# A change to a kernel

A Trainium2 kernel in raw Bass. Each change is traced through the code before it is run; then its result is given, and at the end why.

## The inputs

The reference program's inputs, by name, type and shape:

~~~text
x: float32 [8, 128, 512]
ctx_4096: float32 [8, 128, 512]
g_xattn: float32 [2]
g_ffn: float32 [2]
L0_xattn_Wq: float32 [512, 4096]
L0_xattn_Wk: float32 [512, 1024]
L0_xattn_Wv: float32 [512, 1024]
L0_xattn_Wo: float32 [4096, 512]
L0_xattn_q_norm_w: float32 [128]
L0_xattn_k_norm_w: float32 [128]
L0_ffn_w_gate: float32 [1376, 512]
L0_ffn_w_up: float32 [1376, 512]
L0_ffn_w_down: float32 [512, 1376]
L1_ffn_router_w: float32 [512, 16]
L1_ffn_router_b: float32 [16]
L1_ffn_router_bias: float32 [16]
L1_ffn_ew1: float32 [16, 512, 128]
L1_ffn_eb1: float32 [16, 128]
L1_ffn_ew2: float32 [16, 512, 128]
L1_ffn_eb2: float32 [16, 128]
L1_ffn_ew3: float32 [16, 128, 512]
L1_ffn_eb3: float32 [16, 512]
L1_ffn_sw1: float32 [512, 256]
L1_ffn_sb1: float32 [256]
L1_ffn_sw2: float32 [512, 256]
L1_ffn_sb2: float32 [256]
L1_ffn_sw3: float32 [256, 512]
L1_ffn_sb3: float32 [512]
~~~

## The kernel

This version passes the check below. Parts that the changes do not touch are left out, as marked.

~~~python
from contextlib import ExitStack
import concourse.bass as bass
from concourse import mybir
F32 = mybir.dt.float32
F32R = mybir.dt.float32r
ALU = mybir.AluOpType
ACT = mybir.ActivationFunctionType
AX = mybir.AxisListType
BF16 = mybir.dt.bfloat16
I32 = mybir.dt.int32
I8 = mybir.dt.int8
U32 = mybir.dt.uint32
P = 128
D = 512
KC = D // P
NB = 8
G = 8
R = 4
PAIRS = NB // 2
# ... lines 20 to 27 left out
E = 16
EG = 4
TOP = 2
SHARED = 2
BLOCKS = NB * TOP
TILES = BLOCKS + E - 1
TL = 32
# ... lines 35 to 37 left out
CTX_SCALE = float(P) ** -0.5
# ... lines 39 to 44 stand in the diff
        def sb(name, shape, dt=F32):
            return top.enter_context(nc.sbuf_tensor(name, shape, dt))
        def sem(name):
            return top.enter_context(nc.semaphore(name))
        x_sb = sb("x_sb", [P, NB, D])
        ident = sb("ident", [P, P])
# ... lines 51 to 55 left out
        ln_mv = [sb(f"ln_mv{i}", [P, NB, 2]) for i in range(2)]
# ... lines 57 to 59 left out
        router_wr = sb("router_wr", [P, KC, E])
        router_wh = sb("router_wh", [P, KC, E], F32R)
# ... lines 62 to 67 left out
        pos_row = sb("pos_row", [P, P])
# ... lines 69 to 76 left out
        sel = sb("sel", [P, P])
        sel_t = sb("sel_t", [P, TL + 2], F32R)
# ... lines 79 to 81 left out
        place_id = sb("place_id", [P, TOP * NB])
        start = nc.sbuf_base
        at = [start]
        def put(name, shape, dt=F32):
            size = 4
            for n in shape[1:]:
                size *= n
            t = nc.alloc_sbuf_tensor_at(name, shape, dt, offset=at[0])
            at[0] += -(-size // 32) * 32
            return t
# ... lines 92 to 117 left out
        here = at[0]
        ctx_raw = put("ctx_raw", [P, KC, NB * P])
        at[0] = here
# ... lines 121 to 124 left out
        at[0] = start
# ... lines 126 to 139 left out
        tr_end, at[0] = at[0], tr_at
        twice = put("twice", [P, 2, 2 * D], I32)
        whole = put("whole", [P, 2, 2 * D], I8)
        at[0] = tr_end
        stage_at = at[0]
        at[0] = stage_at - NB * P * 4
        gate_t = put("gate_t", [P, NB * P], F32R)
        at[0] = gu_at
        s_raw = put("s_raw", [P, SHARED, EW])
        at[0] = gu_at - 2 * EW * 4
        weights_at = at[0]
        y_back = put("y_back", [P, NB, TOP * D])
        at[0] = stage_at
# ... lines 153 to 168 stand in the diff
        at[0] += 2 * D * 4 + 2 * D * 4
        bias_t = put("bias_t", [P, EW // 2], F32R)
        inner_at = at[0]
        expert_0_at = inner_at + SHARED * 2 * D * 4
        at[0] = start
        x_cols = put("x_cols", [P, BLOCKS * D])
        at[0] = start + 8 * D * 4
        s_rows = put("s_rows", [P, 4, D])
        moved = [(expert_0_at - weights_at) // 4, (expert_1_at - weights_at) // 4]
        at[0] = weights_at
        weights = put("weights", [P, max(moved) + EW])
        at[0] = inner_at
        iq = put("iq", [P, CH, NB * P], F32R)
        silu_gate = put("silu_gate", [P, 2, D])
        at[0] = inner_at
        at[0] = gu_at + SHARED * EW * 4
        e12_hi = put("e12_hi", [P, 2, 2 * KC, P], F32R)
        e12_lo = put("e12_lo", [P, 2, 2 * KC, P], F32R)
        at[0] = inner_at + 2 * SHARED * 2 * D * 4
# ... lines 188 to 190 left out
        e_h = put("e_h", [P, 2, D])
        h_hi = put("h_hi", [P, SHARED, 2, D], F32R)
        h_lo = put("h_lo", [P, SHARED, 2, D], F32R)
        logits_t = put("logits_t", [E, 2, 4 * P])
        here = at[0]
        at[0] = inner_at
        block_w = put("block_w", [P, 2, 2 * D])
        at[0] = inner_at + 2 * SHARED * 2 * D * 4
        y_rows = put("y_rows", [P, 2, D])
        at[0] = e_h_at + 2 * D * 4
        diagonal = put("diagonal", [P, len(PE_TILES) * TOP, P])
        at[0] = here
        r_score, r_masked, r_work, r_rest, r_both, slot = (
            put(n, [P, NB, E]) for n in ("r_score", "r_masked", "r_work", "r_rest", "r_both", "slot"))
        here = at[0]
# ... lines 206 to 223 stand in the diff
        g_silu = put("g_silu", [P, 2, P])
        g_ht = put("g_ht", [P, 2, P])
        bank = [top.enter_context(nc.psum_tensor(f"bank{i}", [P, 512], F32)) for i in range(8)]
        ln_rows = [first_rows, moe_rows]
# ... lines 228 to 235 left out
        x_loaded = [sem(f"x_loaded{i}") for i in range(PAIRS)]
# ... lines 237 to 240 left out
        ctx_loaded = [sem(f"ctx_loaded{i}") for i in range(PAIRS)]
# ... lines 242 to 247 left out
        ln_transposed = [sem(f"ln_transposed{i}") for i in range(2)]
        ln_hi_ready = [sem(f"ln_hi_ready{i}") for i in range(2)]
        ln_lo_ready = [sem(f"ln_lo_ready{i}") for i in range(2)]
# ... lines 251 to 272 left out
        s_loaded = sem("s_loaded")
# ... lines 274 to 282 stand in the diff
        x_rows_turned, x_cols_ready = sem("x_rows_turned"), sem("x_cols_ready")
        g_done, g_silu_ready, g_ht_ready = sem("g_done"), sem("g_silu_ready"), sem("g_ht_ready")
        block_w_ready = sem("block_w_ready")
# ... lines 286 to 292 stand in the diff
        wd_hi_ready = sem("wd_hi_ready")
# ... lines 294 to 306 left out
        context_done = sem("context_done")
# ... lines 308 to 315 stand in the diff
        e_lo_ready = sem("e_lo_ready")
# ... lines 317 to 319 left out
        h_hi_ready = sem("h_hi_ready")
        h_lo_ready = sem("h_lo_ready")
# ... lines 322 to 334 stand in the diff
            return eng.matmul(out_ap, a_hi, b_hi, start=False, stop=stop)
        def ln_bank(s, i):
            if s == 0 and NB // 2 <= i < NB:
                return bank[i - 2]
            return bank[6 + i % 2] if s == 0 and NB <= i < 2 * NB else bank[2 * s + i % 2]
        shared_order = ((0, 0), (1, 0), (0, 1), (1, 1))
# ... lines 341 to 366 left out
        def _(sp):
# ... lines 368 to 373 left out
            def load_group(g):
                first = isinstance(g, int)
# ... lines 376 to 436 left out
            def load_weights(first, last):
                for e in range(first, last):
                    at_w = moved[e] if e < 2 else e * EW
                    sp.dma_start(weights[:, at_w:at_w + EW], r_w[e, :, :]).then_inc(weights_loaded, 16)
# ... lines 441 to 449 left out
            load_weights(0, 1)
            load_weights(7, 14)
            sp.wait_ge(x2_ready, 2 * NB)
# ... lines 453 to 469 stand in the diff
            sp.wait_ge(stored, 16 * NB)
        @block.gpsimd
        def _(pool):
            pool.memset(ident[:, :], 0.0).then_inc(consts_ready, 1)
# ... lines 474 to 479 left out
            def routing_maps():
# ... lines 481 to 490 left out
                pool.memset(first_step[:, E:E + 1], float(TL)).then_inc(maps_ready, 1)
# ... lines 492 to 494 left out
                pool.memset(sel[:, :], 0.0).then_inc(maps_ready, 1)
# ... lines 496 to 571 left out
            def gu_low(c, j, width):
                pool.wait_ge(gu_hi_ready, c + 1)
                pool.tensor_tensor(gu_lo[:, j, :, :, 0:width].rearrange("p a c n -> p (a c) n"),
                                   gu_raw[:, j, :, :, 0:width].rearrange("p a c n -> p (a c) n"),
                                   gu_hi[:, j, :, :, 0:width].bitcast(F32).rearrange("p a c n -> p (a c) n"),
                                   ALU.subtract).then_inc(gu_lo_ready, 1)
            def wd_low(c, j, width):
                pool.wait_ge(wd_hi_ready, c + 1)
                dst = bass.ds(c, 1)
                pool.tensor_tensor(wd_lo[0:width, dst, :].rearrange("p a n -> p (a n)"), wd_raw[0:width, j, :],
                                   wd_hi[0:width, dst, :].rearrange("p a n -> p (a n)").bitcast(F32),
                                   ALU.subtract).then_inc(wd_lo_ready, 1)
# ... lines 584 to 591 left out
            for t in range(3, NB):
# ... lines 593 to 601 stand in the diff
                                   e12_hi[:, e, :, :].bitcast(F32).rearrange("p c n -> p (c n)"),
                                   ALU.subtract).then_inc(e_lo_ready, 1)
            def outer_low(e):
                pool.wait_ge(e_hi_ready, SHARED + e + 1)
                pool.tensor_tensor(e3_lo[:, e, :], s_raw[:, e, 2 * D:EW], e3_hi[:, e, :].bitcast(F32),
                                   ALU.subtract).then_inc(e_lo_ready, 1)
# ... lines 608 to 615 left out
            def hidden_low(n):
                pool.wait_ge(h_hi_ready, n + 1)
                e, half = shared_order[n]
                pool.tensor_tensor(h_lo[:, e, half, :], e_h[:, n % 2, :], h_hi[:, e, half, :].bitcast(F32),
                                   ALU.subtract).then_inc(h_lo_ready, 1)
# ... lines 621 to 623 left out
            pool.wait_ge(ln_transposed[0], 3 * NB)
            pool.memset(first_rows[:, :, :], 0.0).then_inc(gate_step, 1)
# ... lines 626 to 632 stand in the diff
            pool.wait_ge(gate_step, 4)
# ... lines 634 to 643 stand in the diff
                    .then_inc(x_rows_loaded[j % 4], 16)
            def scatter(j):
                pool.wait_ge(y_rows_ready, j + 1)
                pool.indirect_dma_start(y_dram[:, :], bass.IndirectOffsetOnAxis(ap=place_i[:, j:j + 1], axis=0),
                                        y_rows[:, j % 2, :], None, bounds_check=TOP * NB * P - 1, oob_is_err=False)\
                    .then_inc(y_stored[j % 2], 16)
            for j in range(4):
                gather(j)
            pool.wait_ge(tokens_ready, 2)
# ... lines 653 to 658 left out
        def _(act):
            def ln_high(i, dst, s=0):
                act.wait_ge(ln_transposed[s], i + 1)
                act.activation(dst, ln_bank(s, i)[:, :].rearrange("p (c n) -> p c n", c=KC), ACT.Copy)\
                   .then_inc(ln_hi_ready[s], 1)
            def wkv_high(g):
                act.wait_ge(wkv_loaded, g * 16 + 16)
                act.wait_ge(kv_done, g * (2 * PAIRS))
                act.activation(wkv_hi[:, :, :], wkv_raw[:, :, :], ACT.Copy).then_inc(wkv_hi_ready, 1)
            def wq_high(g):
                act.wait_ge(wq_loaded, g * 16 + 16)
                act.wait_ge(q_done, g * (2 * PAIRS))
                for h in range(R):
                    cols = slice(h * HD, h * HD + HD)
                    act.activation(wq_hi[:, :, cols], wq_raw[:, :, cols], ACT.Copy).then_inc(wq_hi_ready, 1)
            def wo_high(g):
                act.wait_ge(wo_loaded, g * 16 + 16)
                act.wait_ge(y_done, g * NB)
                for h in range(R):
                    act.activation(wo_hi[:, h, :], wo_raw[:, h, :], ACT.Copy).then_inc(wo_hi_ready, 1)
# ... lines 679 to 826 left out
            def outer_high(e):
                act.activation(e3_hi[:, e, :], s_raw[:, e, 2 * D:EW], ACT.Copy).then_inc(e_hi_ready, 1)
            def silu_of(n):
                e, half = shared_order[n]
                act.wait_ge(h_done, 2 * n + 1)
                if n >= 2:
                    act.wait_ge(h_lo_ready, n - 1)
                act.activation(e_h[:, n % 2, :], inner_bank(n, 0)[:, :], ACT.Silu, bias=b12[:, e, 0:1]).then_inc(silu_ready, 1)
            def hidden_high(n):
                e, half = shared_order[n]
                act.wait_ge(h_ready, n + 1)
                act.activation(h_hi[:, e, half, :], e_h[:, n % 2, :], ACT.Copy).then_inc(h_hi_ready, 1)
            def shared_rows(t):
                act.wait_ge(e_done, t + 1)
# ... lines 841 to 847 stand in the diff
# ... lines 848 to 859 left out
            def copy_logits(half):
                act.wait_ge(router_done, half + 1)
                act.activation(logits_t[:, half, :], route_bank[half][0:E, :], ACT.Copy).then_inc(logits_copied, 1)
            for s in range(NB + 3):
# ... lines 864 to 869 left out
# ... lines 870 to 876 stand in the diff
                        act.wait_ge(context_done, s - 1)
                    act.activation(sim[:, :], bank[6][:, 0:P], ACT.Exp, bias=sim_bias[:, :], scale=CTX_SCALE,
                                   accum_out=sim_sum[:, :]).then_inc(sim_exp, 1)
# ... lines 880 to 895 left out
            act.activation(gate_rows_of[:, :, 0:2, 0:E].bitcast(F32R),
                           gate_rows_of[:, :, 2, 0:E].unsqueeze(2).broadcast_to([P, NB, 2, E]), ACT.Copy)\
               .then_inc(gate_step, 1)
            hidden_high(2)
# ... lines 900 to 907 stand in the diff
# ... lines 908 to 910 left out
# ... lines 911 to 917 stand in the diff
# ... lines 918 to 924 left out
            def take_y(j):
                act.wait_ge(r_done, j + 1)
                if j >= 2:
                    act.wait_ge(y_stored[j % 2], 16 * (j // 2))
                act.activation(y_rows[:, j % 2, :], bank[6 + j % 2][:, :], ACT.Copy).then_inc(y_rows_ready, 1)
# ... lines 930 to 932 left out
            for j in range(TILES):
                if j + 1 < TILES:
                    routed_silu(j + 1)
# ... lines 936 to 941 stand in the diff
                act.wait_ge(sum_copied, n + 1)
                act.dma_start(out[t, :, :], x_sb[:, t, :]).then_inc(stored, 16)
        @block.vector
        def _(dve):
            def ln_stats_of(i, t, s=0):
                dve.bn_stats(ln_stats[s][:, i % NB, :], x_sb[:, t, :]).then_inc(ln_stat[s], 1)
                dve.wait_ge(ln_stat[s], 3 * i + 1)
                dve.bn_aggr(ln_mv[s][:, i % NB, :], ln_stats[s][:, i % NB, :]).then_inc(ln_stat[s], 1)
                dve.wait_ge(ln_stat[s], 3 * i + 2)
                dve.tensor_scalar(ln_var[s][:, i % NB, :], ln_mv[s][:, i % NB, 1:2], LN_EPS, None, ALU.add)\
# ... lines 952 to 962 stand in the diff
                dve.tensor_tensor(lo, ln_bank(s, i)[:, :].rearrange("p (c n) -> p c n", c=KC), hi.bitcast(F32),
                                  ALU.subtract).then_inc(ln_lo_ready[s], 1)
# ... lines 965 to 970 left out
            def k_norm(pair):
# ... lines 972 to 974 left out
                for i in range(4):
                    dve.tensor_tensor_reduce(k_junk[:, i, :], k_rows[:, i, :], k_rows[:, i, :], 1.0 / HD, 0.0, ALU.mult,
                                             ALU.add, k_ss[:, i:i + 1]).then_inc(k_ss_ready, 1)
                dve.wait_ge(k_ss_ready, pair * 4 + 4)
                dve.tensor_scalar(k_var[:, :], k_ss[:, :], RMS_EPS, None, ALU.add).then_inc(k_var_ready, 1)
# ... lines 980 to 1202 left out
            def step(ins):
                steps[0] += 1
                ins.then_inc(router_step, 1)
                dve.wait_ge(router_step, steps[0])
# ... lines 1207 to 1282 left out
            def router_choice():
                step(dve.tensor_scalar(r_low[:, :, :], r_above[:, :, :], EG_KEPT - 0.5, LOW, ALU.is_gt, ALU.mult))
                step(dve.tensor_tensor(by_group(r_masked), by_group(r_score), spread(r_low[:, :, :], E // EG), ALU.add))
                first_of_largest(r_masked[:, :, :], E, r_work[:, :, :], r_pick[:, 0, :, :], pick_order[:, 0:NB])
                step(dve.scalar_tensor_tensor(out=r_rest[:, :, :], in0=r_pick[:, 0, :, :], scalar=LOW,
# ... lines 1288 to 1299 stand in the diff
                                              in1=pos_row[:, 0:E], op0=ALU.min, op1=ALU.add))
                step(dve.tensor_scalar(sel_from[:, :], first_step[:, 0:E], token_id[:, 0:1], None, ALU.is_le))
                for col in (0, 32):
                    dve.scalar_tensor_tensor(out=sel[:, col:col + E], in0=first_step[:, 1:E + 1], scalar=token_id[:, 0:1],
                                             in1=sel_from[:, :], op0=ALU.is_gt, op1=ALU.mult).then_inc(sel_step, 1)
            def places():
                step(dve.tensor_tensor(slot[:, :, :], start_slot[:, :].unsqueeze(1).broadcast_to([P, NB, E]),
                                       bank[6][:, 0:NB * E].rearrange("p (t e) -> p t e", e=E), ALU.add))
                step(dve.tensor_tensor(r_mult[:, :, :, :], r_pick[:, :, :, :],
                                       slot[:, :, :].unsqueeze(1).broadcast_to([P, TOP, NB, E]), ALU.mult))
                step(dve.tensor_reduce(dest[:, :].rearrange("p (c t) -> p c t", c=TOP), r_mult[:, :, :, :], AX.X, ALU.add))
                step(dve.tensor_scalar(dest_block[:, :], dest[:, :], 0.5 - P / 2, 1.0 / P, ALU.add, ALU.mult))
# ... lines 1312 to 1348 stand in the diff
                step(dve.tensor_tensor(r_mult[:, :, :, :], r_pick[:, :, :, :],
                                       gates[:, :, :].unsqueeze(1).broadcast_to([P, TOP, NB, E]), ALU.mult))
                step(dve.tensor_reduce(slot_gates[:, :].rearrange("p (c t) -> p c t", c=TOP), r_mult[:, :, :, :], AX.X,
                                       ALU.add))
            def hidden(n):
                e, half = shared_order[n]
                dve.wait_ge(silu_ready, n + 1)
# ... lines 1356 to 1365 stand in the diff
            def routed_hidden(j):
# ... lines 1367 to 1369 left out
                dve.scalar_tensor_tensor(out=g_ht[:, j % 2, :], in0=bank[j % 2][:, P:2 * P], scalar=block_b[:, 1, j:j + 1],
                                         in1=g_silu[:, j % 2, :], op0=ALU.add, op1=ALU.mult).then_inc(g_ht_ready, 1)
            def take_weights(j):
# ... lines 1373 to 1378 left out
                at_w = dve.value_load(offset_i[0:1, j:j + 1], min_val=0, max_val=max(moved))
# ... lines 1380 to 1386 stand in the diff
                dve.wait_ge(e_done, NB)
                for t in PE_TILES:
                    for c in range(TOP):
                        col = c * NB + t
                        dve.tensor_scalar(diagonal[:, PE_TILES.index(t) * TOP + c, :], ident[:, :],
# ... lines 1392 to 1399 stand in the diff
            take_logits(0)
# ... lines 1401 to 1403 left out
            router_groups()
# ... lines 1405 to 1419 stand in the diff
                routed_hidden(j)
                if j + 2 < TILES:
# ... lines 1422 to 1431 left out
        def _(pe):
            pe.wait_ge(consts_ready, 6)
# ... lines 1434 to 1440 stand in the diff
                half = i // 2
# ... lines 1442 to 1465 left out
            def kv_half(g, p, half):
                pair = g * PAIRS + p
                first = isinstance(pair, int) and pair == 0 and half == 0
                if half == 0:
                    if p == 0:
                        pe.wait_ge(wkv_lo_ready, 1 if first else 2 * g + 2)
# ... lines 1472 to 1635 left out
            pe.wait_ge(ln_lo_ready[0], NB + NB // 2)
# ... lines 1637 to 1664 left out
            def context(t):
# ... lines 1666 to 1669 left out
                pe.matmul(bank[7][:, :], sim[:, :], ctx_rows[:, t % 2, :], start=True, stop=True)\
# ... lines 1671 to 1677 stand in the diff
                    pe.wait_ge(silu_ready, 1)
# ... lines 1679 to 1689 left out
            def inner_part(n, i, chunks=range(KC)):
                e, half = shared_order[n]
                if i == 0 and 0 in chunks:
                    pe.wait_ge(e_lo_ready, e + 1)
                    if n >= 2:
                        pe.wait_ge(h_ready, n - 1)
                tok = slice(half * D, half * D + D)
                for k in chunks:
                    mm = three(pe, inner_bank(n, i)[:, :], e12_hi[:, e, i * KC + k, :], e12_lo[:, e, i * KC + k, :],
                               xt_hi[:, k, tok], xt_lo[:, k, tok], k == 0, k == KC - 1)
                if KC - 1 in chunks:
                    mm.then_inc(h_done, 1)
            def outer(t):
                half, tok = t // 4, slice(t % 4 * P, t % 4 * P + P)
                if t % 4 == 0:
                    pe.wait_ge(e_lo_ready, 2 * SHARED)
                    pe.wait_ge(h_lo_ready, 2 * half + 2)
# ... lines 1707 to 1713 stand in the diff
                if t < 2:
                    pe.wait_ge(gate_step, 8)
                pe.matmul(bank[4 + t % 2][:, :], gate_t[:, t * P:t * P + P], bias_t[:, 2 * P:EW // 2],
                          start=False, stop=True).then_inc(e_done, 1)
            def turn_gates():
# ... lines 1719 to 1721 left out
                for t in range(NB):
# ... lines 1723 to 1729 stand in the diff
                for back in range(1, NB + 1):
# ... lines 1731 to 1749 stand in the diff
                pe.matmul(bank[6][0:1, 0:TL], expert_at[0:E, :], sel_t[0:E, 0:TL].bitcast(F32), start=True,
                          stop=True)
                pe.matmul(bank[6][0:1, TL:2 * TL], block_at[0:E, 0:1], sel_t[0:E, 0:TL].bitcast(F32), start=True,
# ... lines 1753 to 1758 stand in the diff
                    pe.wait_ge(x_cols_ready, j - 1)
                else:
                    pe.wait_ge(h_ready, 2 * SHARED)
                for c in range(KC):
                    mm = pe.transpose(bank[2 + j % 2][:, c * P:c * P + P], x_rows[:, j % 4, c * P:c * P + P], ident[:, :])
                mm.then_inc(x_rows_turned, 1)
            def routed_inner(j):
                if j < BLOCKS:
# ... lines 1767 to 1791 left out
            for s in range(NB + 2):
# ... lines 1793 to 1810 left out
                if s == NB - 1:
                    pe.wait_ge(down_cut, 4 * (NB - 1) + 2)
                    inner_part(0, 0, range(0, 2))
                if s == NB:
# ... lines 1815 to 1838 stand in the diff
            pe.wait_ge(logits_ready, 2)
# ... lines 1840 to 1853 stand in the diff
            def load_offset(j):
                at_weights.append(pe.value_load(offset_i[0:1, j:j + 1], min_val=0, max_val=max(moved)))
                at_cols.append(pe.value_load(offset_i[0:1, TL + j:TL + j + 1], min_val=0, max_val=min(j, BLOCKS - 1) * D))
# ... lines 1857 to 1862 left out
            for j in range(TILES):
# ... lines 1864 to 1868 left out
                if j + 4 < TILES:
# ... lines 1870 to 1879 stand in the diff
                mm.then_inc(summed, 1)
def kernel(**inputs):
# ... lines 1882 to 1924 left out
    rows_dram = nc.dram_tensor("rows_dram", (NB * P, D), F32, kind="Internal").ap()
    y_dram = nc.dram_tensor("y_dram", (TOP * NB * P, D), F32, kind="Internal").ap()
    build(nc, rows_dram=rows_dram, y_dram=y_dram, out=out, **args)
    r = run_bass_kernel_spmd(nc, [arrays], core_ids=[0])
    return r.results[0]["out"]
~~~

## The check

Each version is built for the chip and then run in the instruction-level simulator with its race detector on. The run must end, and the outputs must be finite and agree with the reference within bounds. A version can fail by a data race, a semaphore race, a deadlock, NaN or inf, wrong values, a read of memory that it has not written, or a refusal by the build. The simulator fills memory that was never written with NaN and refuses most reads of bytes that still belong to an earlier tile.

## Change 1, to the kernel above

~~~diff
--- before.py
+++ after.py
@@ -39,6 +39,7 @@
 LOW = -3.0e38
 EG_KEPT = 2
 PE_TILES = (2, 5)
+LOADS = ((0, 1), (1, 1), (2, 2), (4, 2), (6, 1), (7, 1))
 def build(nc, x, ctx, ctx_t, g_xattn, g_ffn, wq, wkv, wo, q_w, k_w, w_gate, w_up, w_down, router_w, router_b,
           router_bias, s_w, s_b12, r_w, e_b, rows_dram, y_dram, out):
     with ExitStack() as top:
@@ -153,16 +154,12 @@
         ctx_rows = put("ctx_rows", [P, 2, D])
         ctx_cols = put("ctx_cols", [P, 2, KC, P])
         q3 = put("q3", [P, KC, P])
-        sim = put("sim", [P, P])
         rows_at = at[0]
         bias_raw = put("bias_raw", [P, EW // 2])
         at[0] = rows_at
-        moe_rows = put("moe_rows", [P, 2, D])
-        sim_max, sim_bias = put("sim_max", [P, 1]), put("sim_bias", [P, 1])
-        sim_sum, sim_inv = put("sim_sum", [P, 1]), put("sim_inv", [P, 1])
+        moe_rows = put("moe_rows", [P, 3, D])
         at[0] = stage_at
         at_pos = put("at_pos", [P, TOP * NB, P], F32R)
-        at_token = put("at_token", [P, TOP * NB, BLOCKS + TL], F32R)
         at[0] = stage_at
         x_rows = put("x_rows", [P, 4, D])
         expert_1_at = at[0]
@@ -206,18 +203,24 @@
         at[0] = here - 5 * NB * E * 4
         at_block = put("at_block", [P, TOP * NB, BLOCKS])
         at[0] = here
+        sim = put("sim", [P, P])
+        at[0] = here
         r_pick = put("r_pick", [P, TOP, NB, E])
         r_mult = put("r_mult", [P, TOP, NB, E])
         r_gmax, r_above, r_low = (put(n, [P, NB, EG]) for n in ("r_gmax", "r_above", "r_low"))
         r_over, r_same = (put(n, [P, NB, EG, EG]) for n in ("r_over", "r_same"))
         r_stat = put("r_stat", [P, NB])
         pick_order = put("pick_order", [P, TOP * NB])
+        sim_max, sim_bias = put("sim_max", [P, 1]), put("sim_bias", [P, 1])
+        sim_sum, sim_inv = put("sim_sum", [P, 1]), put("sim_inv", [P, 1])
+        at[0] -= 4 * 32
         start_slot, start_block, sel_from = (put(n, [P, E]) for n in ("start_slot", "start_block", "sel_from"))
         first_step = put("first_step", [P, E + 1])
         slots_before = put("slots_before", [P, E, E])
         dest, dest_block, dest_pos, dest_step = (put(n, [P, TOP * NB]) for n in ("dest", "dest_block", "dest_pos",
                                                                                  "dest_step"))
-        at[0] = expert_1_at + 4 * D * 2
+        at[0] = inner_at
+        at_token = put("at_token", [P, TOP * NB, BLOCKS + TL], F32R)
         at_step = put("at_step", [P, TOP * NB, TL])
         at[0] = e_h_at
         block_b = put("block_b", [P, 2, TL])
@@ -274,9 +277,9 @@
         weights_loaded = sem("weights_loaded")
         bias_step = sem("bias_step")
         diagonal_ready, summed, sum_copied = sem("diagonal_ready"), sem("summed"), sem("sum_copied")
-        rows_stored = [sem(f"rows_stored{i}") for i in range(2)]
+        rows_stored = [sem(f"rows_stored{i}") for i in range(3)]
         maps_ready = sem("maps_ready")
-        chosen_ready, ranks_done, sel_step = (sem(n) for n in ("chosen_ready", "ranks_done", "sel_step"))
+        rank_step, sel_step = (sem(n) for n in ("rank_step", "sel_step"))
         offset_ready = sem("offset_ready")
         places_ready, tokens_done, tokens_ready = sem("places_ready"), sem("tokens_done"), sem("tokens_ready")
         x_rows_loaded = [sem(f"x_rows_loaded{i}") for i in range(4)]
@@ -286,7 +289,7 @@
         gate_step = sem("gate_step")
         r_done, y_rows_ready = sem("r_done"), sem("y_rows_ready")
         y_stored = [sem(f"y_stored{i}") for i in range(2)]
-        y_loaded = [sem(f"y_loaded{i}") for i in range(PAIRS)]
+        y_loaded = [sem(f"y_loaded{i}") for i in range(len(LOADS))]
         r_added = sem("r_added")
         gu_hi_ready = sem("gu_hi_ready")
         gu_lo_ready = sem("gu_lo_ready")
@@ -308,8 +311,7 @@
         x3_ready = sem("x3_ready")
         router_done = sem("router_done")
         logits_ready = sem("logits_ready")
-        router_w_hi = sem("router_w_hi")
-        router_w_ready = sem("router_w_ready")
+        router_w_step = sem("router_w_step")
         router_step = sem("router_step")
         router_exp = sem("router_exp")
         e_hi_ready = sem("e_hi_ready")
@@ -322,13 +324,25 @@
         e_done = sem("e_done")
         e_rows_ready = sem("e_rows_ready")
         e_added = sem("e_added")
-        e_direct = sem("e_direct")
         logits_copied = sem("logits_copied")
         logits_turned = sem("logits_turned")
         moe_small_loaded = sem("moe_small_loaded")
         silu_gate_ready = [sem(f"silu_gate_ready{i}") for i in range(2)]
         inter_ready = [sem(f"inter_ready{i}") for i in range(2)]
         dve_tiles = [t for t in range(NB) if t not in PE_TILES]
+        def rows_are_stored(eng):
+            for i in range(3):
+                eng.wait_ge(rows_stored[i], 16 * len(range(i, NB, 3)))
+        def load_y(eng, some):
+            for i in range(2):
+                eng.wait_ge(y_stored[i], 16 * ((TILES + 1 - i) // 2))
+            for n in some:
+                t, count = LOADS[n]
+                eng.dma_start(y_back[:, t:t + count, :],
+                              y_dram[t * TOP * P:(t + count) * TOP * P, :].rearrange("(t p c) n -> p t (c n)", t=count, c=TOP))\
+                   .then_inc(y_loaded[n], 16)
+        def load_of(t):
+            return max(n for n, (first, _) in enumerate(LOADS) if first <= t)
         def three(eng, out_ap, a_hi, a_lo, b_hi, b_lo, start, stop):
             eng.matmul(out_ap, a_lo, b_hi, start=start, stop=False)
             eng.matmul(out_ap, a_hi, b_lo, start=False, stop=False)
@@ -453,17 +467,12 @@
             load_weights(14, E)
             sp.wait_ge(e_lo_ready, 2 * SHARED)
             load_weights(2, 4)
+            sp.wait_ge(ln_transposed[1], NB)
+            rows_are_stored(sp)
+            load_weights(1, 2)
             sp.wait_ge(h_done, 4 * SHARED)
             load_weights(4, 7)
-            sp.wait_ge(tokens_done, 1)
-            load_weights(1, 2)
-            for i in range(2):
-                sp.wait_ge(y_stored[i], 16 * ((TILES + 1 - i) // 2))
-            for t in range(NB):
-                if t >= 4:
-                    sp.wait_ge(y_loaded[t % 4], 16)
-                sp.dma_start(y_back[:, t, :], y_dram[t * TOP * P:(t + 1) * TOP * P, :].rearrange("(p c) n -> p (c n)", c=TOP))\
-                  .then_inc(y_loaded[t % 4], 16)
+            load_y(sp, range(0, len(LOADS), 2))
             for n, t in enumerate(dve_tiles):
                 sp.wait_ge(r_added, TOP * (n + 1))
                 sp.dma_start(out[t, :, :], x_sb[:, t, :]).then_inc(stored, 16)
@@ -593,9 +602,9 @@
                 ln_root(NB + t)
             wd_low(0, 0, P)
             chunks(pool, next_low)
-            pool.wait_ge(router_w_hi, 1)
+            pool.wait_ge(router_w_step, 1)
             pool.tensor_tensor(router_wl[:, :, :], router_wr[:, :, :], router_wh[:, :, :].bitcast(F32),
-                               ALU.subtract).then_inc(router_w_ready, 1)
+                               ALU.subtract).then_inc(router_w_step, 1)
             def inner_low(e):
                 pool.wait_ge(e_hi_ready, e + 1)
                 pool.tensor_tensor(e12_lo[:, e, :, :].rearrange("p c n -> p (c n)"), s_raw[:, e, 0:2 * D],
@@ -626,7 +635,7 @@
             pool.wait_ge(gate_step, 1)
             pool.memset(gate_rows_of[:, :, 0:2, E:SELF], 1.0).then_inc(gate_step, 1)
             hidden_low(1)
-            pool.wait_ge(chosen_ready, 1)
+            pool.wait_ge(rank_step, 1)
             pool.wait_ge(gate_step, 2)
             pool.tensor_tensor(gate_rows_of[:, :, 2, 0:E], chosen_b[:, 0:NB, :], r_score[:, :, :], ALU.mult)\
                 .then_inc(gate_step, 1)
@@ -634,10 +643,8 @@
             pool.tensor_tensor(gate_rows_of[:, :, 2, 0:E], gate_rows_of[:, :, 2, 0:E], gate_rows_of[:, :, 0, 0:E],
                                ALU.subtract).then_inc(gate_step, 1)
             hidden_low(2)
-            hidden_low(3)
             pool.wait_ge(tokens_ready, 1)
-            for i in range(2):
-                pool.wait_ge(rows_stored[i], 8 * NB)
+            rows_are_stored(pool)
             def gather(j):
                 pool.indirect_dma_start(x_rows[:, j % 4, :], None, rows_dram[:, :],
                                         bass.IndirectOffsetOnAxis(ap=token_i[:, j:j + 1], axis=0))\
@@ -841,7 +848,7 @@
                 act.activation(s_rows[:, t, :], bank[4 + t % 2][:, :], ACT.Copy, scale=gate_rows[:, 3:4])\
                    .then_inc(e_rows_ready, 1)
             act.wait_ge(moe_small_loaded, 16 * 7)
-            act.activation(router_wh[:, :, :], router_wr[:, :, :], ACT.Copy).then_inc(router_w_hi, 1)
+            act.activation(router_wh[:, :, :], router_wr[:, :, :], ACT.Copy).then_inc(router_w_step, 1)
             act.activation(bias_t[:, :], bias_raw[:, :], ACT.Copy).then_inc(bias_step, 1)
             def down_whole(t):
                 cols = slice(t % 2 * D, t % 2 * D + D)
@@ -870,7 +877,7 @@
                 if 0 <= s - 3 < NB:
                     t = s - 3
                     ln_high(t, xt_hi[:, :, t * P:t * P + P], 1)
-                    act.dma_start(rows_dram[t * P:t * P + P, :], moe_rows[:, t % 2, :]).then_inc(rows_stored[t % 2], 16)
+                    act.dma_start(rows_dram[t * P:t * P + P, :], moe_rows[:, t % 3, :]).then_inc(rows_stored[t % 3], 16)
                 if 0 <= s - 1 < NB:
                     act.wait_ge(sim_bias_ready, s)
                     if s >= 2:
@@ -900,8 +907,7 @@
             for half in range(2):
                 act.wait_ge(gate_step, 6)
                 act.activation(gate_t[:, half * D:half * D + D], bank[half][:, :], ACT.Copy).then_inc(gate_step, 1)
-            for i in range(2):
-                act.wait_ge(rows_stored[i], 8 * NB)
+            rows_are_stored(act)
             shared_rows(0)
             shared_rows(1)
             silu_of(3)
@@ -911,7 +917,7 @@
             def take_x_cols(j):
                 act.wait_ge(x_rows_turned, j + 1)
                 if j == 8:
-                    act.wait_ge(e_added, 4)
+                    act.wait_ge(e_added, NB)
                 act.activation(x_cols[:, j * D:j * D + D], bank[2 + j % 2][:, :], ACT.Copy)\
                    .then_inc(x_cols_ready, 1)
             def routed_silu(j):
@@ -936,6 +942,7 @@
                 if j + 2 < BLOCKS:
                     take_x_cols(j + 2)
                 take_y(j)
+            load_y(act, range(1, len(LOADS), 2))
             for n, t in enumerate(PE_TILES):
                 act.wait_ge(summed, n + 1)
                 act.activation(x_sb[:, t, :], bank[n][:, :], ACT.Copy).then_inc(sum_copied, 1)
@@ -952,11 +959,12 @@
                    .then_inc(ln_stat[s], 1)
             def ln_rows_of(i, t, s=0):
                 dve.wait_ge(ln_rstd_ready[s], i + 1)
-                if i >= 2:
-                    dve.wait_ge(ln_transposed[s], i - 1)
+                ring = 2 if s == 0 else 3
+                if i >= ring:
+                    dve.wait_ge(ln_transposed[s], i + 1 - ring)
                     if s == 1:
-                        dve.wait_ge(rows_stored[i % 2], 16 * (i // 2))
-                dve.tensor_scalar(ln_rows[s][:, i % 2, :], x_sb[:, t, :], ln_mv[s][:, i % NB, 0:1],
+                        dve.wait_ge(rows_stored[i % 3], 16 * (i // 3))
+                dve.tensor_scalar(ln_rows[s][:, i % ring, :], x_sb[:, t, :], ln_mv[s][:, i % NB, 0:1],
                                   ln_rstd[s][:, i % NB, :], ALU.subtract, ALU.mult).then_inc(ln_row_ready[s], 1)
             def ln_low(i, hi, lo, s=0):
                 dve.wait_ge(ln_hi_ready[s], i + 1)
@@ -1288,12 +1296,13 @@
                                               in1=r_masked[:, :, :], op0=ALU.mult, op1=ALU.add))
                 first_of_largest(r_rest[:, :, :], E, r_work[:, :, :], r_pick[:, 1, :, :], pick_order[:, NB:TOP * NB])
                 dve.tensor_tensor(chosen_b[:, 0:NB, :], r_pick[:, 0, :, :], r_pick[:, 1, :, :], ALU.add)\
-                    .then_inc(chosen_ready, 1)
-            def step_ranges():
-                dve.wait_ge(ranks_done, 1)
+                    .then_inc(rank_step, 1)
+            def start_slots():
+                dve.wait_ge(rank_step, 2)
                 step(dve.tensor_tensor(slots_before[:, :, :], tri[:, :, :],
                                        bank[6][:, NB * E:NB * E + E].unsqueeze(1).broadcast_to([P, E, E]), ALU.mult))
                 step(dve.tensor_reduce(start_slot[:, :], slots_before[:, :, :], AX.X, ALU.add))
+            def step_ranges():
                 step(dve.tensor_scalar(start_block[:, :], start_slot[:, :], 0.5 - P / 2, 1.0 / P, ALU.add, ALU.mult))
                 step(dve.tensor_scalar(start_block[:, :], start_block[:, :], ROUND, ROUND, ALU.add, ALU.subtract))
                 step(dve.scalar_tensor_tensor(out=first_step[:, 0:E], in0=start_block[:, :], scalar=float(BLOCKS - 1),
@@ -1312,37 +1321,39 @@
                 step(dve.tensor_scalar(dest_block[:, :], dest_block[:, :], ROUND, ROUND, ALU.add, ALU.subtract))
                 step(dve.scalar_tensor_tensor(out=dest_pos[:, :], in0=dest_block[:, :], scalar=-float(P), in1=dest[:, :],
                                               op0=ALU.mult, op1=ALU.add))
-                take_selection()
-                step(dve.scalar_tensor_tensor(out=dest_step[:, :], in0=dest_block[:, :], scalar=float(E),
-                                              in1=pick_order[:, :], op0=ALU.add, op1=ALU.subtract))
                 dve.wait_ge(x3_ready, NB)
-                for i in range(2):
-                    dve.wait_ge(rows_stored[i], 8 * NB)
+                rows_are_stored(dve)
                 dve.wait_ge(ln_transposed[1], NB)
                 step(dve.tensor_tensor(at_block[:, :, :], pos_row[:, 0:BLOCKS].unsqueeze(1).broadcast_to([P, TOP * NB, BLOCKS]),
                                        dest_block[:, :].unsqueeze(2).broadcast_to([P, TOP * NB, BLOCKS]), ALU.is_equal))
-                step(dve.tensor_tensor(at_step[:, :, :], pos_row[:, 0:TL].unsqueeze(1).broadcast_to([P, TOP * NB, TL]),
-                                       dest_step[:, :].unsqueeze(2).broadcast_to([P, TOP * NB, TL]), ALU.is_equal))
                 for c in range(TOP):
                     some = slice(c * NB, c * NB + NB)
                     dve.tensor_tensor(at_token[:, some, 0:BLOCKS], at_block[:, some, :],
                                       token_id[:, :].unsqueeze(2).broadcast_to([P, NB, BLOCKS]), ALU.mult)\
                         .then_inc(places_ready, 1)
-                    dve.tensor_tensor(at_token[:, some, BLOCKS:BLOCKS + TL], at_step[:, some, :],
-                                      place_id[:, some].unsqueeze(2).broadcast_to([P, NB, TL]), ALU.mult)\
-                        .then_inc(places_ready, 1)
                     dve.tensor_tensor(at_pos[:, some, :], pos_row[:, :].unsqueeze(1).broadcast_to([P, NB, P]),
                                       dest_pos[:, some].unsqueeze(2).broadcast_to([P, NB, P]), ALU.is_equal)\
                         .then_inc(places_ready, 1)
+            def step_places():
+                step(dve.scalar_tensor_tensor(out=dest_step[:, :], in0=dest_block[:, :], scalar=float(E),
+                                              in1=pick_order[:, :], op0=ALU.add, op1=ALU.subtract))
+                step(dve.tensor_tensor(at_step[:, :, :], pos_row[:, 0:TL].unsqueeze(1).broadcast_to([P, TOP * NB, TL]),
+                                       dest_step[:, :].unsqueeze(2).broadcast_to([P, TOP * NB, TL]), ALU.is_equal))
+                dve.tensor_tensor(at_token[:, :, BLOCKS:BLOCKS + TL], at_step[:, :, :],
+                                  place_id[:, :].unsqueeze(2).broadcast_to([P, TOP * NB, TL]), ALU.mult)\
+                    .then_inc(places_ready, 1)
             def take_selection():
                 dve.wait_ge(sel_step, 3)
-                dve.tensor_copy(sel_t[:, :], bank[7][:, 0:TL + 2]).then_inc(sel_step, 1)
+                dve.tensor_copy(sel_t[:, :], bank[6][:, 4 * TL + P:5 * TL + P + 2]).then_inc(sel_step, 1)
             def take_tokens():
                 dve.wait_ge(tokens_done, 1)
                 dve.tensor_copy(token_i[:, :], bank[7][:, 64:64 + BLOCKS]).then_inc(tokens_ready, 1)
-                dve.wait_ge(tokens_done, 2)
+            def take_places():
+                dve.wait_ge(tokens_done, 3)
                 dve.tensor_scalar(place_i[:, :], bank[7][:, 64 + BLOCKS:64 + BLOCKS + TL], float(NOWHERE), None, ALU.add)\
                     .then_inc(tokens_ready, 1)
+            def take_offsets():
+                dve.wait_ge(tokens_done, 2)
                 dve.tensor_copy(offset_i[:, :], bank[6][0:1, 0:2 * TL]).then_inc(offset_ready, 1)
             def gate_slots():
                 step(dve.tensor_scalar(gates[:, :, :], r_score[:, :, :], gate_rows[:, 3:4], None, ALU.mult))
@@ -1356,10 +1367,15 @@
                 dve.wait_ge(h_done, 2 * n + 2)
                 dve.scalar_tensor_tensor(out=e_h[:, n % 2, :], in0=inner_bank(n, 1)[:, :], scalar=b12[:, e, 1:2],
                                          in1=e_h[:, n % 2, :], op0=ALU.add, op1=ALU.mult).then_inc(h_ready, 1)
+            def hidden_low(n):
+                e, half = shared_order[n]
+                dve.wait_ge(h_hi_ready, n + 1)
+                dve.tensor_tensor(h_lo[:, e, half, :], e_h[:, n % 2, :], h_hi[:, e, half, :].bitcast(F32),
+                                  ALU.subtract).then_inc(h_lo_ready, 1)
             def add_shared(t):
                 dve.wait_ge(e_done, t + 1)
                 dve.scalar_tensor_tensor(out=x_sb[:, t, :], in0=bank[4 + t % 2][:, :], scalar=gate_rows[:, 3:4],
-                                         in1=x_sb[:, t, :], op0=ALU.mult, op1=ALU.add).then_inc(e_direct, 1)
+                                         in1=x_sb[:, t, :], op0=ALU.mult, op1=ALU.add).then_inc(e_added, 1)
             def add_shared_rows(t):
                 dve.wait_ge(e_rows_ready, t + 1)
                 dve.tensor_tensor(x_sb[:, t, :], s_rows[:, t, :], x_sb[:, t, :], ALU.add).then_inc(e_added, 1)
@@ -1380,7 +1396,7 @@
                 dve.tensor_copy(block_w[:, j % 2, :], weights[:, bass.ds(at_w, 2 * D)]).then_inc(block_w_ready, 1)
             def take_biases():
                 dve.wait_ge(tokens_done, 2)
-                dve.wait_ge(h_lo_ready, 3)
+                dve.wait_ge(h_lo_ready, 4)
                 dve.tensor_copy(block_b[:, :, :].rearrange("p c n -> p (c n)"), bank[6][:, P:P + 2 * TL])\
                     .then_inc(offset_ready, 1)
             def gate_diagonals():
@@ -1392,8 +1408,8 @@
                                           slot_gates[:, col:col + 1], None, ALU.mult).then_inc(diagonal_ready, 1)
             def add_routed(c, t):
                 n = TOP * dve_tiles.index(t) + c
-                dve.wait_ge(y_loaded[t % 4], 16 * (t // 4 + 1))
-                dve.wait_ge(r_added, n) if c else dve.wait_ge(e_added, t + 1) if t < 4 else dve.wait_ge(e_direct, t - 3)
+                dve.wait_ge(y_loaded[load_of(t)], 16)
+                dve.wait_ge(r_added, n) if c else dve.wait_ge(e_added, NB)
                 dve.scalar_tensor_tensor(out=x_sb[:, t, :], in0=y_back[:, t, c * D:c * D + D],
                                          scalar=slot_gates[:, c * NB + t:c * NB + t + 1], in1=x_sb[:, t, :],
                                          op0=ALU.mult, op1=ALU.add).then_inc(r_added, 1)
@@ -1405,15 +1421,21 @@
             hidden(1)
             router_choice()
             hidden(2)
+            start_slots()
+            places()
             step_ranges()
-            places()
+            take_tokens()
             hidden(3)
-            take_tokens()
+            take_selection()
+            take_offsets()
+            hidden_low(3)
+            step_places()
             take_biases()
+            take_places()
+            add_shared(4)
+            add_shared(5)
             take_weights(0)
             take_weights(1)
-            add_shared(4)
-            add_shared(5)
             add_shared(6)
             add_shared(7)
             for j in range(TILES):
@@ -1434,7 +1456,7 @@
             def turn_rows(i, s=0):
                 pe.wait_ge(ln_row_ready[s], i + 1)
                 for c in range(KC):
-                    mm = pe.transpose(ln_bank(s, i)[:, c * P:c * P + P], ln_rows[s][:, i % 2, c * P:c * P + P],
+                    mm = pe.transpose(ln_bank(s, i)[:, c * P:c * P + P], ln_rows[s][:, i % (2 if s == 0 else 3), c * P:c * P + P],
                                       ident[:, :])
                 mm.then_inc(ln_transposed[s], 1)
             def kv_tile(pair, p, i, halves=False):
@@ -1671,7 +1693,7 @@
                   .then_inc(context_done, 1)
             def route(half):
                 pe.wait_ge(ln_lo_ready[1], 4 * half + 4)
-                pe.wait_ge(router_w_ready, 1)
+                pe.wait_ge(router_w_step, 2)
                 if half == 0:
                     pe.wait_ge(down_cut, 4 * (NB - 2) + 2)
                 else:
@@ -1707,7 +1729,7 @@
                 if 2 <= t < 6:
                     pe.wait_ge(e_rows_ready, t - 1)
                 if t >= 6:
-                    pe.wait_ge(e_direct, t - 5)
+                    pe.wait_ge(e_added, t - 5)
                 for e in range(SHARED):
                     three(pe, bank[4 + t % 2][:, :], h_hi[:, e, half, tok], h_lo[:, e, half, tok], e3_hi[:, e, :],
                           e3_lo[:, e, :], e == 0, False)
@@ -1723,7 +1745,7 @@
                     mm = pe.transpose(bank[t // 4][:, t % 4 * P:t % 4 * P + P], rows[:, t, :], ident[:, :])
                 mm.then_inc(gate_step, 1)
             def rank_tokens():
-                pe.wait_ge(chosen_ready, 1)
+                pe.wait_ge(rank_step, 1)
                 width = (NB + 1) * E
                 pe.matmul(bank[6][:, 0:width], before_t[:, :], chosen_b[:, :, :].rearrange("p t e -> p (t e)"),
                           start=True, stop=False)
@@ -1731,19 +1753,20 @@
                     mm = pe.matmul(bank[6][:, back * E:width], ones_b[:, :],
                                    chosen_b[:, 0:NB + 1 - back, :].rearrange("p t e -> p (t e)"), start=False,
                                    stop=(back == NB))
-                mm.then_inc(ranks_done, 1)
+                mm.then_inc(rank_step, 1)
             def turn_selection():
                 pe.wait_ge(sel_step, 2)
-                pe.transpose(bank[7][:, 0:TL + 2], sel[0:TL + 2, :], ident[0:TL + 2, 0:TL + 2])\
+                pe.transpose(bank[6][:, 4 * TL + P:5 * TL + P + 2], sel[0:TL + 2, :], ident[0:TL + 2, 0:TL + 2])\
                     .then_inc(sel_step, 1)
             def gather_tokens():
+                for c in range(TOP):
+                    pe.wait_ge(places_ready, 2 * c + 2)
+                    for q in range(c * NB, c * NB + NB):
+                        mm = pe.matmul(bank[7][:, 64:64 + BLOCKS], at_pos[:, q, :], at_token[:, q, 0:BLOCKS],
+                                       start=(q == 0), stop=(q == TOP * NB - 1))
+                mm.then_inc(tokens_done, 1)
+            def gather_offsets():
                 pe.wait_ge(sel_step, 4)
-                for c in range(TOP):
-                    pe.wait_ge(places_ready, 3 * c + 3)
-                    for q in range(c * NB, c * NB + NB):
-                        mm = pe.matmul(bank[7][:, 64:64 + BLOCKS + TL], at_pos[:, q, :], at_token[:, q, :], start=(q == 0),
-                                       stop=(q == TOP * NB - 1))
-                mm.then_inc(tokens_done, 1)
                 for i in range(2):
                     pe.matmul(bank[6][:, P + i * TL:P + i * TL + TL], bias_t[:, i * P:i * P + P], sel_t[:, 0:TL],
                               start=True, stop=True)
@@ -1753,6 +1776,13 @@
                           stop=False)
                 pe.matmul(bank[6][0:1, TL:2 * TL], block_at[0:1, 1:2], pos_row[0:1, 0:TL], start=False,
                           stop=True).then_inc(tokens_done, 1)
+            def gather_places():
+                pe.wait_ge(places_ready, 2 * TOP + 1)
+                pe.wait_ge(tokens_ready, 1)
+                for q in range(TOP * NB):
+                    mm = pe.matmul(bank[7][:, 64 + BLOCKS:64 + BLOCKS + TL], at_pos[:, q, :],
+                                   at_token[:, q, BLOCKS:BLOCKS + TL], start=(q == 0), stop=(q == TOP * NB - 1))
+                mm.then_inc(tokens_done, 1)
             def turn_x_rows(j):
                 pe.wait_ge(x_rows_loaded[j % 4], 16 * (j // 4 + 1))
                 if j >= 2:
@@ -1815,24 +1845,23 @@
                     inner_part(0, 0, range(3, KC))
                 if s == NB + 1:
                     pe.wait_ge(ln_hi_ready[0], 3 * NB)
-                    inner_part(0, 1, range(0, 2))
+                    inner_part(0, 1)
+                    pe.wait_ge(ln_lo_ready[1], NB - 1)
+                    inner_part(1, 0, range(0, 1))
                 if 0 <= s - 2 < NB:
                     if s - 2 >= 2:
                         pe.wait_ge(ln_lo_ready[1], s - 3)
                     turn_rows(s - 2, 1)
                 if 0 <= s - 1 < NB:
                     context(s - 1)
-            inner_part(0, 1, range(2, KC))
-            pe.wait_ge(ln_lo_ready[1], NB - 1)
-            inner_part(1, 0, range(0, 1))
+            inner_part(1, 0, range(1, 2))
             turn_logits(0)
-            inner_part(1, 0, range(1, 2))
+            inner_part(1, 0, range(2, KC))
             route(1)
-            inner_part(1, 0, range(2, 3))
+            pe.wait_ge(ln_lo_ready[1], NB)
+            inner_part(1, 1, range(0, 1))
             turn_logits(1)
-            inner_part(1, 0, range(3, KC))
-            pe.wait_ge(ln_lo_ready[1], NB)
-            inner_part(1, 1)
+            inner_part(1, 1, range(1, KC))
             inner_part(2, 0)
             inner_part(2, 1)
             inner_part(3, 0)
@@ -1840,14 +1869,17 @@
             pe.wait_ge(bias_step, 3)
             rank_tokens()
             inner_part(3, 1)
-            turn_selection()
             turn_gates()
             outer(0)
             outer(1)
             outer(2)
             gather_tokens()
+            turn_selection()
             outer(3)
-            for t in range(4, NB):
+            gather_offsets()
+            outer(4)
+            gather_places()
+            for t in range(5, NB):
                 outer(t)
             pe.wait_ge(offset_ready, 1)
             at_weights, at_cols = [], []
@@ -1870,10 +1902,10 @@
                     load_offset(j + 4)
             for n, t in enumerate(PE_TILES):
                 pe.wait_ge(diagonal_ready, TOP * (n + 1))
-                pe.wait_ge(e_added, t + 1) if t < 4 else pe.wait_ge(e_direct, t - 3)
+                pe.wait_ge(e_added, NB)
                 pe.wait_ge(r_done, TILES)
                 pe.matmul(bank[n][:, :], ident[:, :], x_sb[:, t, :], start=True, stop=False)
-                pe.wait_ge(y_loaded[t % 4], 16 * (t // 4 + 1))
+                pe.wait_ge(y_loaded[load_of(t)], 16)
                 for c in range(TOP):
                     mm = pe.matmul(bank[n][:, :], diagonal[:, n * TOP + c, :], y_back[:, t, c * D:c * D + D], start=False,
                                    stop=(c == TOP - 1))
~~~

### Trace

1. Hunks in order.
 - `LOADS` is added: six (tile, count) pairs.
 - `sim` and the `sim_*` scalars leave the stage area. `moe_rows` grows to 3 slots, and `at_token` leaves its place after `at_pos`.
 - `sim` goes over `r_pick`, the `sim_*` scalars over `start_slot`/`start_block`, and `at_token`/`at_step` to `inner_at`.
 - Semaphores: `rows_stored` ×3, `rank_step`, `y_loaded` ×6 and `router_w_step`; `e_direct` merges into `e_added`.
 - Helpers `rows_are_stored`, `load_y` and `load_of`.
 - SP: `load_weights(1, 2)` comes earlier; the y loads are split between SP and ACT.
 - Pool: `hidden_low(3)` moves to DVE; the rows waits change.
 - ACT: store slot `t % 3`; `take_x_cols(8)` waits `e_added` NB.
 - DVE: `ln_rows_of` ring 3; `start_slots`, `step_places`, `take_places` and `take_offsets` are split out and reordered.
 - PE: `turn_selection` goes to bank 6; `gather_tokens` splits into tokens (bank 7, 64:80), offsets (bank 6) and places (bank 7, 80:112); inner parts are reordered.

2. `LOADS` covers 0, 1, 2-3, 4-5, 6, 7. `load_of(3)` gives 2 and `load_of(5)` gives 3. Each `y_loaded[n]` gets one DMA and its readers wait for 16. In `(t p c) n -> p t (c n)`, c and n are adjacent, so the shapes agree at [P, count, 2D]. Both issuers wait on all of `y_stored` first.

3. Does the third `moe_rows` slot reach `bias_t`? From `stage_at`: `ctx_rows` 4096, `ctx_cols` 4096 and `q3` 2048 put `rows_at` at +10240. Three slots of 2048 end at +16384. `bias_t` starts after `x_rows` (8192) and the skip of 4096 + 4096, at +16384. They touch without overlapping.

4. Ring of 3: for i = 3 DVE waits `ln_transposed[1]` 1 and `rows_stored[0]` 16. For i = 7 it waits 5 and `rows_stored[1]` 32. The totals in `rows_are_stored` are 48, 48 and 32, matching tiles 0/3/6, 1/4/7 and 2/5. This closes.

5. `load_weights(1, 2)` writes +8192 to +14336 of the stage, over `q3` and `moe_rows` slots 0 and 1. SP first waits `ln_transposed[1]` NB and every row store. PE issues `turn_rows(7, 1)` at s = 9, after `context(7)`, and the Trainium skill's TensorE page states that matmuls complete in program order, so the context readers are done. `at_token` is no longer there.

6. Shared counters. `rank_step`: DVE makes it 1, PE waits for 1 and makes it 2. `router_w_step`: ACT makes it 1, Pool waits for 1 and makes it 2. `h_lo_ready`: the DVE increment follows `h_hi_ready` 4, which needs `silu_of(3)`, which waited for 2; so a wait for 2 can only be met by Pool's first two. The remaining waits ask for 4.

7. `e_added`: the printed DVE order puts `add_shared(4)` and `add_shared(5)` first, so 1 and 2 release bank 4 for `outer(6)` and bank 5 for `outer(7)`. The calls of `add_shared_rows` are in lines left out; the printed ones do not contradict this.

8. Is there a cycle among the reordered parts? PE: outer 0-2, `gather_tokens`, `turn_selection`, `outer(3)`, `gather_offsets`, `outer(4)`, `gather_places`, outer 5-7. DVE: `places` brings `places_ready` to 4, `step_ranges` brings `sel_step` to 2, `take_tokens` needs `tokens_done` 1, then `hidden(3)`, `take_selection` (`sel_step` 3 to 4) and `take_offsets` (`tokens_done` 2). `hidden_low(3)` gives `h_lo_ready` 4 for `outer(4)`, `step_places` gives `places_ready` 5, and `take_places` needs `tokens_done` 3. Each wait has its source earlier on the other queue. `hidden_high(3)` is in lines left out.

9. Bank 6: ranks use 0:144, selection 256:290, offsets 0:64 and biases 128:192. `places` reads bank 6 before `step_ranges` raises `sel_step` to 2, so `turn_selection` comes after. `gather_offsets` waits `sel_step` 4, raised by the copy out. In bank 7 `gather_places` waits `pe.wait_ge(tokens_ready, 1)`, so `take_tokens` has read 64:80. The bank is guarded.

10. Does anything overwrite the SBUF operands of the late `gather_places`? Its stationary operand is `at_pos[:, q, :]`. The layout reads `at[0] = stage_at`, `at_pos = put("at_pos", [P, TOP * NB, P], F32R)`, then `at[0] = stage_at`, `x_rows = put("x_rows", [P, 4, D])`. `at_pos` has 16 × 128 × 4 = 8192 bytes per partition and `x_rows` 4 × 512 × 4 = 8192: the same bytes exactly.

11. Who writes `x_rows`, and after which wait? Pool: `pool.wait_ge(tokens_ready, 1)`, `rows_are_stored(pool)`, then `for j in range(4): gather(j)`, each an indirect DMA into `x_rows[:, j % 4, :]`. The wait for `tokens_ready` 2 stands after these four gathers. In the old code `tokens_ready` 1 followed a `tokens_done` that ended the only reads of `at_pos`, so the overlay was safe.

12. In the new code `tokens_ready` 1 comes from `take_tokens`, after `tokens_done` 1, which ends only the token group. PE then issues `gather_places`, waiting `places_ready` 5 and the same `tokens_ready` 1, and reads `at_pos[:, 0, :]` to `at_pos[:, 15, :]`. Gather 0 writes over `at_pos` q = 0..3, gather 1 over q = 4..7, and so on to q = 15.

13. Could another wait put the reads first? `rows_are_stored(pool)` concerns row stores only, met already before `places` wrote `at_pos`. Pool's earlier `hidden_low(2)` needs nothing from `gather_places`. Could a wait put the gathers after? None of the four names `tokens_done` 3 or `tokens_ready` 2. On the PE side nothing before `gather_places` waits on `x_rows_loaded`. The two sides are unordered, and in time the gathers probably land first: `gather_places` still waits for `hidden(3)`, `gather_offsets`, `hidden_low(3)`, `step_places` and `outer(4)`.

14. The rest, briefly. `at_token` (3072) and `at_step` (2048) lie under `block_w` at `inner_at`; `take_weights(0)` runs on DVE after `take_places` has waited `tokens_done` 3, so that overlay is ordered. `sim` under `r_pick` cannot be fully checked against earlier buffers, as lines are left out.

15. Weighing: one certain fault, on every schedule. The Pool gathers write `x_rows` over `at_pos` after `tokens_ready` 1, while PE's `gather_places` reads `at_pos` after the same value. Unordered write and read of SBUF is what the race detector reports; wrong `place_i` values, and so wrong scatters, would be the later consequence. The forecast is a data race.

Verdict before the run: it fails with a data race (chance of passing: 3 in 100).

### Result

The version failed with a data race.

~~~text
RaceCondition: Single-core race (core 0)
READ(at_pos_107) without proper synchronization with prior op WRITE(x_rows_108) that updates x_rows_loaded0 to 16, but this READ only waited on x_rows_loaded0 >= 0. The prior op is SDMA packets on SWDGE queue 0 (qPoolDynamic) engines 0,1,2,3,4,5,6,7,8,9,10,11,12,13,14,15 (#0 on engine 0).
Prior Instruction I-672 :  PL DMACopy out=[dt.float32@x_rows_108_set:[[2048, 128], [1, 512]]] in=[dt.float32@rows_dram_set:[[512, 1024], [1, 512]], dt.uint32@token_i_set:[[16, 128], [1, 1]], R[Pool_last_index_670]] queue=qPoolDynamic mode=Copy oob_is_err=True cce_op=AluOpType.bypass single_packet=False ant_dge_precooked=False  update:S[x_rows_loaded0]+=16
Current Instruction I-8418 :  PE Matmult wait:S[tokens_ready]>=1 out=[dt.float32@bank7_set+80:[[512, 128], [1, 32]]] in=[dt.float32r@at_token_156_set+16:[[768, 128], [1, 32]], dt.float32r@at_pos_107_set:[[2048, 128], [1, 128]]] start_tensor_calc=True stop_tensor_calc=False tile_size=(128, 128) tile_position=(0, 0) 
~~~

## Trying a fix

Steps 10 to 13 found this: the PE `Matmult` I-8418 reads `at_pos_107` having waited on `x_rows_loaded0 >= 0`, beside gather I-672's write of `x_rows_108`. Pool can wait for `tokens_done` 3; moving `at_pos` needs 8192 free bytes no printed line shows.

~~~diff
--- before.py
+++ after.py
@@ -645,4 +645,5 @@
             hidden_low(2)
             pool.wait_ge(tokens_ready, 1)
+            pool.wait_ge(tokens_done, 3)
             rows_are_stored(pool)
             def gather(j):
~~~

The third `tokens_done` increment is on the last matmul of `gather_places`, so all four gathers then follow every read of `at_pos`. That matmul's printed waits need nothing Pool does after `hidden_low(2)`, so no cycle is visible. The new wait adds no increment or space. The main risk is a second fault behind the first, in the moved expert loads, the merged `e_added` or the split y loads, whose users are partly left out. Chance of passing: 76 in 100.

The patched version passed the check.

The pass confirms the order: `tokens_done` 3 puts the four gathers after the last read of `at_pos`. This cures the fault; the patched version was not run on a chip. Given up is what the split of `gather_tokens` allowed: the first four gathers could follow the token group alone. They now also follow `turn_selection`, `outer(3)`, `gather_offsets`, `outer(4)` and `gather_places` on PE; the other parts of the change stay.

## Why change 1 failed

The deciding rule is in the code's layout and waits: a wait protects an overlay only if it follows the last read of the bytes. Before the change, one `gather_tokens` read all columns of `at_token`, and Pool's wait followed its end. A chip would be exposed too: the Trainium skill's page on the architecture states that the engines run in parallel and synchronize only through semaphores, and no semaphore orders the gathers after the reads. If a gather lands first, the overwritten `at_pos` can give wrong places (not run).

The trace in hindsight. The forecast was right and by the right cause; steps 10 to 13 decided it, and they hold. One sentence of step 6 is false: it says that the remaining `h_lo_ready` waits ask for 4, but `silu_of(2)` waits for 1 (`act.wait_ge(h_lo_ready, n - 1)`). That wait too can only be met by Pool, so nothing rests on the slip. Step 13's "the gathers probably land first" is a guess that the verdict did not need; the message does list the gather as the prior op. Steps 7, 8 and 14 leave open the `add_shared_rows` calls, `hidden_high(3)` and `sim` under `r_pick`, whose lines are left out; the patched version passes without touching them, which settles them for the simulator only.

To carry over. When one group of matmuls is split and part of it is moved later, list every buffer laid over its operands and check that the wait releasing that buffer's writer still follows the last read.
